# A change to a kernel

A Trainium2 kernel in Tile for eight cores. Each change is traced through the code before it is run; then its result is given, and at the end why.

## The reference

~~~python
import numpy as np
import jax
import jax.numpy as jnp
def _softmax(x, axis=-1):
    return jax.nn.softmax(x, axis=axis)
def _gelu(x):
    return jax.nn.gelu(x, approximate=True)
def _silu(x):
    return jax.nn.silu(x)
def _sigmoid(x):
    return jax.nn.sigmoid(x)
def _layernorm(x, axis=-1, eps=1e-05):
    m = jnp.mean(x, axis=axis, keepdims=True)
    v = jnp.var(x, axis=axis, keepdims=True)
    return (x - m) / jnp.sqrt(v + eps)
def _scatter_add(tgt, idx, src, axis=0):
    return tgt.at[idx].add(src)
def _segment_sum(src, seg, n):
    return jax.ops.segment_sum(src, seg, n)
kernel_name = 'mk_macaron_d1_jaxref_r8_21c69f'
def setup_float32(seed: int=0):
    np.random.seed(seed)
    _w = jnp.asarray
    def _L0_attn_setup():
        import jax, jax.numpy as jnp
        import numpy as np
        HIDDEN = 256
        HEADS = 16
        HEAD_DIM = HIDDEN // HEADS
        key = jax.random.key(0)
        kx, kq, kk, kv, ko = jax.random.split(key, 5)
        s = 1.0 / np.sqrt(HIDDEN)
        return {'x': jax.random.normal(kx, (2, 256, HIDDEN), dtype=jnp.float32), 'Wq': jax.random.normal(kq, (HIDDEN, HIDDEN), dtype=jnp.float32) * s, 'Wk': jax.random.normal(kk, (HIDDEN, HIDDEN), dtype=jnp.float32) * s, 'Wv': jax.random.normal(kv, (HIDDEN, HIDDEN), dtype=jnp.float32) * s, 'Wo': jax.random.normal(ko, (HIDDEN, HIDDEN), dtype=jnp.float32) * s}
    _L0_attn_in = _L0_attn_setup()
    def _L0_ffn_setup():
        import jax, jax.numpy as jnp
        import numpy as np
        HID = 256
        INTER = 1024
        NEXP = 8
        TOPK = 2
        EPS = 1e-05
        def _mock_fused_moe(x, selected_experts, routing_weights, expert_weight):
            y = jnp.einsum('bsh,hd->bsd', x, expert_weight)
            scale = routing_weights.sum(axis=-1, keepdims=True)
            return y * scale
        key = jax.random.key(0)
        ks = jax.random.split(key, 6)
        s = lambda fan_in: 1.0 / np.sqrt(fan_in)
        return {'hidden_states': jax.random.normal(ks[0], (4, 512, HID), dtype=jnp.float32), 'gate_w': jax.random.uniform(ks[1], (HID, NEXP), jnp.float32, -s(HID), s(HID)), 'up_w': jax.random.uniform(ks[2], (HID, INTER), jnp.float32, -s(HID), s(HID)), 'down_w': jax.random.uniform(ks[3], (INTER, HID), jnp.float32, -s(INTER), s(INTER)), 'expert_weight': jax.random.normal(ks[4], (HID, HID), dtype=jnp.float32), 'ln_gamma': jnp.ones((HID,), jnp.float32), 'ln_beta': jnp.zeros((HID,), jnp.float32)}
    _L0_ffn_in = _L0_ffn_setup()
    _d = {'L0_attn_x': _L0_attn_in['x'], 'L0_attn_Wq': _L0_attn_in['Wq'], 'L0_attn_Wk': _L0_attn_in['Wk'], 'L0_attn_Wv': _L0_attn_in['Wv'], 'L0_attn_Wo': _L0_attn_in['Wo'], 'L0_ffn_gate_w': _L0_ffn_in['gate_w'], 'L0_ffn_up_w': _L0_ffn_in['up_w'], 'L0_ffn_down_w': _L0_ffn_in['down_w'], 'L0_ffn_expert_weight': _L0_ffn_in['expert_weight'], 'L0_ffn_ln_gamma': _L0_ffn_in['ln_gamma'], 'L0_ffn_ln_beta': _L0_ffn_in['ln_beta']}
    _x0 = _d['L0_attn_x']
    _d['L0_attn_x'] = jax.random.normal(jax.random.fold_in(jax.random.key(0), 1), (1, 2048, 256), dtype=_x0.dtype)
    del _x0
    return _d
def reference_float32(L0_attn_x, L0_attn_Wq, L0_attn_Wk, L0_attn_Wv, L0_attn_Wo, L0_ffn_gate_w, L0_ffn_up_w, L0_ffn_down_w, L0_ffn_expert_weight, L0_ffn_ln_gamma, L0_ffn_ln_beta):
    def _L0_attn_ref(x, Wq, Wk, Wv, Wo):
        import jax, jax.numpy as jnp
        import numpy as np
        HIDDEN = 256
        HEADS = 16
        HEAD_DIM = HIDDEN // HEADS
        b, s, _ = x.shape
        def split_heads(t):
            return t.reshape(b, s, HEADS, HEAD_DIM).transpose(0, 2, 1, 3)
        Q = split_heads(x @ Wq.T)
        K = split_heads(x @ Wk.T)
        V = split_heads(x @ Wv.T)
        scores = jnp.einsum('bhqd,bhkd->bhqk', Q, K) / jnp.sqrt(jnp.float32(HEAD_DIM))
        causal = jnp.tril(jnp.ones((s, s), dtype=bool))
        scores = jnp.where(causal, scores, jnp.float32(-jnp.inf))
        attn = jax.nn.softmax(scores, axis=-1)
        out = jnp.einsum('bhqk,bhkd->bhqd', attn, V)
        out = out.transpose(0, 2, 1, 3).reshape(b, s, HIDDEN)
        return out @ Wo.T
    def _L0_ffn_ref(hidden_states, gate_w, up_w, down_w, expert_weight, ln_gamma, ln_beta):
        import jax, jax.numpy as jnp
        import numpy as np
        HID = 256
        INTER = 1024
        NEXP = 8
        TOPK = 2
        EPS = 1e-05
        def _mock_fused_moe(x, selected_experts, routing_weights, expert_weight):
            y = jnp.einsum('bsh,hd->bsd', x, expert_weight)
            scale = routing_weights.sum(axis=-1, keepdims=True)
            return y * scale
        residuals = hidden_states
        logits = jnp.einsum('bsh,he->bse', hidden_states, gate_w)
        routing_weights, selected_experts = jax.lax.top_k(logits, TOPK)
        h = jnp.einsum('bsh,hi->bsi', residuals, up_w)
        h = jnp.square(jax.nn.relu(h))
        shared_out = jnp.einsum('bsi,ih->bsh', h, down_w)
        moe_out = _mock_fused_moe(hidden_states, selected_experts, routing_weights, expert_weight)
        y = shared_out + moe_out
        mu = y.mean(axis=-1, keepdims=True)
        var = jnp.mean(jnp.square(y - mu), axis=-1, keepdims=True)
        return (y - mu) * jax.lax.rsqrt(var + EPS) * ln_gamma + ln_beta
    x = L0_attn_x
    x = x + 0.5 * _L0_ffn_ref(_layernorm(x, axis=-1), L0_ffn_gate_w, L0_ffn_up_w, L0_ffn_down_w, L0_ffn_expert_weight, L0_ffn_ln_gamma, L0_ffn_ln_beta)
    x = x + _L0_attn_ref(_layernorm(x, axis=-1), L0_attn_Wq, L0_attn_Wk, L0_attn_Wv, L0_attn_Wo)
    x = x + 0.5 * _L0_ffn_ref(_layernorm(x, axis=-1), L0_ffn_gate_w, L0_ffn_up_w, L0_ffn_down_w, L0_ffn_expert_weight, L0_ffn_ln_gamma, L0_ffn_ln_beta)
    return x
_drawn_inputs = setup_float32
def setup_float32(seed=0):
    import zlib
    import numpy as np
    out = dict(_drawn_inputs(seed))
    spreads = {'L0_ffn_ln_gamma': (1.0, 0.2), 'L0_ffn_ln_beta': (0.0, 0.1)}
    factors = {}
    for name, (base, spread) in spreads.items():
        noise = np.random.default_rng([zlib.crc32(name.encode()), seed]).standard_normal(out[name].shape)
        drawn = base * np.exp(spread * noise) if base else spread * noise
        out[name] = jnp.asarray(drawn.astype(out[name].dtype))
    for name, factor in factors.items():
        out[name] = (out[name] * factor).astype(out[name].dtype)
    return out
def setup_inputs():
    return {k: jnp.asarray(v).astype(jnp.bfloat16) for k, v in setup_float32(0).items()}
def reference(**inputs):
    out = reference_float32(**{k: v.astype(jnp.float32) for k, v in inputs.items()})
    return jax.tree.map(lambda v: v.astype(jnp.bfloat16), out)
~~~

## The kernel

This version passes the check below.

~~~python
from concourse import bass, mybir
F32 = mybir.dt.float32
BF16 = mybir.dt.bfloat16
I32 = mybir.dt.int32
ACT = mybir.ActivationFunctionType
ALU = mybir.AluOpType
AX = mybir.AxisListType
PSUM = bass.MemoryType.PSUM
E = mybir.EngineType
PE, ACTE, DVE = "PE", "ACT", "DVE"
N = 8
EPS = 1e-5
LO, HI = 1e-25, 1e30
SHARD = ("core_a", "core_b", "hbm")
AGE = 0.3
LAT = {PE: 0.20, ACTE: 0.16, DVE: 0.17, None: 0.1}
class Tok:
    def __init__(self, t=None, eng=None):
        self.t, self.eng = t, eng
    def ready(self, eng):
        return self.t + (0.13 if eng == self.eng else LAT[self.eng])
class Sched:
    def __init__(self):
        self.free = {PE: 0.0, ACTE: 0.0, DVE: 0.0}
        self.chains = []
        self.fill = None
        self.cols = 0.0
        self.rate = 1900.0
        self.now = 0.0
        self.slots = {}
    def add(self, gen, pen):
        self.chains.append([gen, pen if callable(pen) else (lambda: pen), next(gen, None)])
    def put(self, slot, tok):
        self.slots[slot] = tok
    def run(self):
        while self.chains:
            best = None
            for c in self.chains:
                req = c[2]
                if req[0] == "get":
                    got = [(self.slots[n].t, n) for n in req[1] if self.slots.get(n)]
                    if not got:
                        continue
                    start = min(got)[0]
                    key = (start + c[1]() - 0.5, 0)
                else:
                    eng, dur, deps = req
                    if any(d.t is None for d in deps):
                        continue
                    ready = start = max([d.ready(eng) for d in deps] + [0.0])
                    if eng:
                        start = max(start, self.free[eng])
                    pen = c[1]()
                    key = (start + pen + 0.4 * dur - (AGE if pen < 0.35 else 0.05) * (start - ready), 1)
                if best is None or key < best[0]:
                    best = (key, c, start)
            assert best, "no chain can go on"
            _, c, start = best
            req = c[2]
            if req[0] == "get":
                name = min((self.slots[n].t, n) for n in req[1] if self.slots.get(n))[1]
                val = (name, self.slots[name])
                self.slots[name] = None
            else:
                eng, dur, _ = req
                if eng == PE and self.fill:
                    n = int((start - self.free[PE] - 0.12) / 0.107)
                    if n > 0:
                        self.fill(n)
                if eng:
                    self.free[eng] = start + dur
                    self.now = start
                if eng == PE:
                    self.cols += dur * self.rate
                val = Tok(start + dur, eng)
                print('SCH %7.2f %-4s %5.2f %s' % (start, eng, dur, getattr(c[0],'__name__','')), [round(d.t,2) for d in req[2]])
            try:
                c[2] = c[0].send(val)
            except StopIteration:
                self.chains.remove(c)
def input_shard_spec():
    return {"L0_attn_x": (None, SHARD, None)}
def kernel(tc, ins, outs):
    nc = tc.nc
    groups = [list(range(N))]
    x_d = ins["L0_attn_x"]
    out_d = outs[0]
    from contextlib import ExitStack
    es = ExitStack()
    with es:
        cst = es.enter_context(tc.tile_pool(name="cst", bufs=1))
        wrk = es.enter_context(tc.tile_pool(name="wrk", bufs=2))
        ppool = es.enter_context(tc.tile_pool(name="ppool", bufs=4))
        ps_a = es.enter_context(tc.tile_pool(name="ps_a", bufs=1, space=PSUM))
        def w_load(eng, name, nm, inner, n_in):
            t = cst.tile([128, n_in, inner], BF16, name=name)
            eng.dma_start(out=t[:], in_=ins[nm][:, :].rearrange("(c p) i -> p c i", p=128))
            return t
        xin2 = cst.tile([128, 2, 256], BF16, name="xin2")
        nc.sync.dma_start(out=xin2[:], in_=x_d[0, :, :].rearrange("(t p) f -> p t f", p=128))
        xh = [xin2[:, h, :] for h in range(2)]
        up = w_load(nc.scalar, "up", "L0_ffn_up_w", 1024, 2)
        gate = w_load(nc.sync, "gate", "L0_ffn_gate_w", 8, 2)
        exw = w_load(nc.sync, "exw", "L0_ffn_expert_weight", 256, 2)
        down = w_load(nc.scalar, "down", "L0_ffn_down_w", 256, 8)
        gam = cst.tile([128, 256], BF16, name="gam")
        nc.sync.dma_start(out=gam[:], in_=ins["L0_ffn_ln_gamma"][None, :].to_broadcast([128, 256]))
        bet = cst.tile([128, 256], BF16, name="bet")
        nc.sync.dma_start(out=bet[:], in_=ins["L0_ffn_ln_beta"][None, :].to_broadcast([128, 256]))
        wqk_n = cst.tile([128, 2, 2, 256], BF16, name="wqk_n")
        for j, nm in enumerate(("L0_attn_Wq", "L0_attn_Wk")):
            for hd in range(2):
                nc.sync.dma_start(out=wqk_n[:, j, hd, :],
                                  in_=ins[nm][:, :].rearrange("(s h a) i -> h s a i", h=2, a=16)[hd])
        wv_n = w_load(nc.sync, "wv_n", "L0_attn_Wv", 256, 2)
        wo_n = w_load(nc.sync, "wo_n", "L0_attn_Wo", 256, 2)
        zer = cst.tile([128, 512], BF16, name="zer")
        nc.vector.memset(zer[:], 0.0)
        nc.scalar.preload_act_table_set("natural_log_exp_and_others")
        ident = cst.tile([128, 128], BF16, name="ident")
        nc.gpsimd.memset(ident[:], 0.0)
        nc.gpsimd.affine_select(out=ident[:], in_=ident[:], compare_op=ALU.not_equal, fill=1.0,
                                base=0, pattern=[[-1, 128]], channel_multiplier=1)
        eps = cst.tile([128, 1], F32, name="eps")
        nc.vector.memset(eps[:], EPS)
        kqT, vraw, vaug = [], [], []
        for h in range(2):
            t = cst.tile([128, 8, 256], BF16, name=f"kqT{h}")
            (nc.gpsimd if h else nc.vector).memset(t[:], 0.0)
            kqT.append(t)
            vraw.append(cst.tile([128, 8, 32], BF16, name=f"vraw{h}"))
            t = cst.tile([128, 8, 2, 17], BF16, name=f"vaug{h}")
            nc.gpsimd.memset(t[:], 1.0)
            vaug.append(t)
        tri = cst.tile([128, 128], BF16, name="tri")
        nc.gpsimd.memset(tri[:], 1.0)
        nc.gpsimd.affine_select(out=tri[:], in_=tri[:], compare_op=ALU.is_ge, fill=0.0,
                                base=0, pattern=[[1, 128]], channel_multiplier=-1)
        gam5 = cst.tile([128, 256], F32, name="gam5")
        nc.gpsimd.tensor_scalar(out=gam5[:], in0=gam[:], scalar1=0.5, scalar2=0.0, op0=ALU.mult, op1=ALU.add)
        bet5 = cst.tile([128, 256], F32, name="bet5")
        nc.gpsimd.tensor_scalar(out=bet5[:], in0=bet[:], scalar1=0.5, scalar2=0.0, op0=ALU.mult, op1=ALU.add)
        wqkT = cst.tile([128, 2, 2, 2, 128], BF16, name="wqkT")
        wvT = cst.tile([128, 2, 2, 128], BF16, name="wvT")
        woT = cst.tile([128, 2, 2, 128], BF16, name="woT")
        ps_x = [None, None]
        speed = [1900.0]
        def open_big(kind):
            if ps_x[1]:
                ps_x[1].close()
            ps_x[1] = ExitStack()
            ps_x[0] = ps_x[1].enter_context(tc.tile_pool(name=f"ps_{kind}", bufs=1, space=PSUM))
            if kind != "s":
                wp = ps_x[0].tile([128, 512], F32, name="wp", tag="wp")
                def fill(n):
                    for _ in range(n):
                        nc.tensor.matmul(wp[:, 0:128], lhsT=zer[:, 0:128], rhs=zer[:, 0:128], start=True, stop=True)
                sch.fill = fill
                for _ in range(WARM if kind == "g" else 0):
                    nc.tensor.matmul(wp[:], lhsT=zer[:, 0:128], rhs=zer[:], start=True, stop=True)
            else:
                sch.fill = None
            speed[0] = 1900.0
        ones = cst.tile([128, 1], BF16, name="ones")
        nc.gpsimd.memset(ones[:], 1.0)
        sch = Sched()
        BIG = ["g0", "g1", "g2"]
        FRONT = ["f0", "f1", "a0", "a1"] + BIG
        BACK = ["f0", "f1"]
        for n in FRONT:
            sch.put(n, Tok(0.0))
        def psum(slot, shape, dt=F32):
            pool = ps_a if slot[0] in "fa" else ps_x[0]
            return pool.tile([128] + shape, dt, name="ps", tag=slot)
        def mm_t(cols):
            return cols / speed[0]
        w_done = {}
        def weight_chain():
            jobs = [("qk", 0), ("qk", 1), ("v", 0), ("o", 0)]
            for i, (kind, kc) in enumerate(jobs):
                arrive = Tok((8.0, 8.2, 8.6, 9.0)[i])
                slot, fr = yield ("get", FRONT)
                t = None
                pt = psum(slot, [2, 2, 128], BF16)
                for z in range(2):
                    t = yield (PE, mm_t(256), [fr, arrive])
                    for y in range(2):
                        if kind == "qk":
                            src = wqk_n[:, z, y, kc * 128:(kc + 1) * 128]
                        else:
                            src = (wv_n if kind == "v" else wo_n)[:, y, z * 128:(z + 1) * 128]
                        nc.tensor.transpose(pt[:, z, y, :], src, ident[:])
                t = yield (ACTE, 0.48, [t])
                dst = wqkT[:, kc] if kind == "qk" else (wvT if kind == "v" else woT)[:]
                nc.scalar.activation(dst, pt[:], ACT.Copy)
                sch.put(slot, t)
                w_done[(kind, kc)].t, w_done[(kind, kc)].eng = t.t, ACTE
        for k in (("qk", 0), ("qk", 1), ("v", 0), ("o", 0)):
            w_done[k] = Tok()
        def setk(tok, src):
            tok.t, tok.eng = src.t, src.eng
        def stats(src, tag, deps):
            t = yield (DVE, 0.335, deps)
            st = wrk.tile([128, 6], F32, name="st", tag="st" + tag)
            nc.vector.bn_stats(out=st[:], in_=src)
            t = yield (DVE, 0.075, [t])
            mv = wrk.tile([128, 2], F32, name="mv", tag="mv" + tag)
            nc.vector.bn_aggr(out=mv[:], in_=st[:])
            return mv, t
        def rsqrt(var, bias, tag, deps):
            t = yield (ACTE, 0.19, deps)
            lv = wrk.tile([128, 1], F32, name="lv", tag="lv" + tag)
            nc.scalar.activation(lv[:], var, ACT.Ln, bias=bias)
            t = yield (ACTE, 0.095, [t])
            rstd = wrk.tile([128, 1], F32, name="rstd", tag="rs" + tag)
            nc.scalar.activation(rstd[:], lv[:], ACT.Exp, scale=-0.5)
            return rstd, t
        def transpose2(xn, tag, deps, slots):
            slot, fr = yield ("get", slots)
            t = yield (PE, mm_t(256), deps + [fr])
            p = psum(slot, [2, 128], BF16)
            for kc in range(2):
                nc.tensor.transpose(p[:, kc, :], xn[:, kc * 128:(kc + 1) * 128], ident[:])
            t = yield (DVE, 0.2, [t])
            o = wrk.tile([128, 2, 128], BF16, name="xnT", tag="xT" + tag)
            nc.vector.tensor_copy(o[:], p[:])
            sch.put(slot, t)
            return o, t
        def ffn(xin, xout, tag, act, deps, slots, pen):
            xb = wrk.tile([128, 256], F32, name="xb", tag="xb" + tag)
            nc.gpsimd.tensor_tensor(out=xb[:], in0=xin[:], in1=bet5[:], op=ALU.add)
            mvx, t = yield from stats(xin[:], tag, deps)
            t = yield (DVE, 0.26, [t])
            xc = wrk.tile([128, 256], BF16, name="xc", tag="xc" + tag)
            nc.vector.tensor_scalar(out=xc[:], in0=xin[:], scalar1=mvx[:, 0:1], scalar2=None, op0=ALU.subtract)
            te2 = yield (DVE, 0.07, [t])
            v1 = wrk.tile([128, 1], F32, name="v1", tag="v1" + tag)
            nc.vector.tensor_scalar(out=v1[:], in0=mvx[:, 1:2], scalar1=EPS, scalar2=EPS ** 0.5,
                                    op0=ALU.add, op1=ALU.mult)
            xT, tx = yield from transpose2(xc, tag, [t], slots)
            te2 = yield (DVE, 0.07, [te2])
            e2 = wrk.tile([128, 1], F32, name="e2", tag="e2" + tag)
            nc.vector.tensor_tensor(out=e2[:], in0=v1[:], in1=v1[:], op=ALU.mult)
            hs = []
            per = 2 if act else 4
            for g in range(8 // per):
                slot_s, fr = yield ("get", slots)
                p = None
                for i in range(per):
                    tm = yield (PE, mm_t(256), [tx, fr])
                    if p is None:
                        p = psum(slot_s, [per, 128])
                    c = per * g + i
                    for kc in range(2):
                        nc.tensor.matmul(p[:, i, :], lhsT=up[:, kc, c * 128:(c + 1) * 128], rhs=xT[:, kc, :],
                                         start=(kc == 0), stop=(kc == 1))
                hq = wrk.tile([128, per, 128], BF16, name="hq", tag=f"hq{g}" + tag)
                r = wrk.tile([128, per, 128], BF16, name="r", tag=f"r{g}" + tag)
                hs += [(hq, i) for i in range(per)]
                def square(g=g, p=p, hq=hq, r=r, tm=tm, slot=slot_s):
                    if act and g % 2:
                        t = yield (ACTE, 0.27, [tm])
                        nc.scalar.activation(r[:], p[:], ACT.Relu)
                        sch.put(slot, t)
                        t = yield (ACTE, 0.31, [t])
                        nc.scalar.activation(hq[:], r[:], ACT.Square)
                    else:
                        for z in range(0, per, 2):
                            t = yield (DVE, 0.33, [tm])
                            nc.vector.tensor_scalar(out=r[:, z:z + 2], in0=p[:, z:z + 2], scalar1=0.0,
                                                    scalar2=None, op0=ALU.max)
                        sch.put(slot, t)
                        t = yield (DVE, 0.1 * per, [t])
                        nc.vector.tensor_tensor(out=hq[:], in0=r[:], in1=r[:], op=ALU.mult)
                    for i in range(per):
                        setk(tok[per * g + i], t)
                if g == 0:
                    tok = [Tok() for _ in range(8)]
                sch.add(square(), pen)
            slot, fr = yield ("get", slots)
            tm = yield (PE, mm_t(256), [fr, tx])
            pg = psum(slot, [264])
            for kc in range(2):
                nc.tensor.matmul(pg[:, 256:264], lhsT=xT[:, kc, :], rhs=gate[:, kc, :], start=(kc == 0), stop=(kc == 1))
            nc.tensor.matmul(pg[:, 0:256], lhsT=xT[:, 0, :], rhs=exw[:, 0, :], start=True, stop=False)
            tm = yield (PE, mm_t(256), [tm])
            nc.tensor.matmul(pg[:, 0:256], lhsT=xT[:, 1, :], rhs=exw[:, 1, :], start=False, stop=True)
            slot2, fr2 = yield ("get", slots)
            py = None
            for c in range(8):
                hq, i = hs[c]
                ty = yield (PE, mm_t(256), [tok[c], fr2])
                if py is None:
                    py = psum(slot2, [256])
                nc.tensor.matmul(py[:], lhsT=hq[:, i, :], rhs=down[:, c, :], start=(c == 0), stop=(c == 7))
                if c == 1:
                    t = yield (DVE, 0.08, [tm])
                    m8 = wrk.tile([128, 8], F32, name="m8", tag="m8" + tag)
                    nc.vector.max(out=m8[:], in_=pg[:, 256:264])
                    t = yield (DVE, 0.07, [t])
                    sc = wrk.tile([128, 1], F32, name="sc", tag="sc" + tag)
                    nc.vector.tensor_tensor(out=sc[:], in0=m8[:, 0:1], in1=m8[:, 1:2], op=ALU.add)
                    te = yield (DVE, 0.39, [t])
                    ye = wrk.tile([128, 256], F32, name="ye", tag="ye" + tag)
                    nc.vector.tensor_scalar(out=ye[:], in0=pg[:, 0:256], scalar1=sc[:], scalar2=None, op0=ALU.mult)
                    sch.put(slot, te)
            t = yield (DVE, 0.335, [te, ty])
            y = wrk.tile([128, 256], F32, name="y", tag="y" + tag)
            nc.vector.tensor_tensor(out=y[:], in0=ye[:], in1=py[:], op=ALU.add)
            sch.put(slot2, t)
            mv, t = yield from stats(y[:], tag + "y", [t])
            tu = yield (DVE, 0.396, [t])
            u = wrk.tile([128, 256], F32, name="u", tag="u" + tag)
            nc.vector.scalar_tensor_tensor(out=u[:], in0=y[:], scalar=mv[:, 0:1], in1=gam5[:],
                                           op0=ALU.subtract, op1=ALU.mult)
            rstd, t = yield from rsqrt(mv[:, 1:2], e2[:], tag + "y", [t])
            t = yield (DVE, 0.396, [t, tu])
            nc.vector.scalar_tensor_tensor(out=xout[:], in0=u[:], scalar=rstd[:], in1=xb[:],
                                           op0=ALU.mult, op1=ALU.add)
            return t
        x1 = [cst.tile([128, 256], F32, name=f"x1_{h}") for h in range(2)]
        qk_here = [Tok(), Tok()]
        v_here = [Tok(), Tok()]
        x1_here = [Tok(), Tok()]
        def stage1(h, tag, slots):
            act = True
            t = yield from ffn(xh[h], x1[h], tag, act, [Tok(XT[h])], slots, PEN[tag])
            mv, t = yield from stats(x1[h][:], tag + "g", [t])
            tc_, = [t]
            rstd, t = yield from rsqrt(mv[:, 1:2], eps[:], tag + "g", [tc_])
            t = yield (DVE, 0.33, [t])
            xn = wrk.tile([128, 256], BF16, name="xn", tag="xn" + tag)
            nc.vector.tensor_scalar(out=xn[:], in0=x1[h][:], scalar1=mv[:, 0:1], scalar2=rstd[:],
                                    op0=ALU.subtract, op1=ALU.mult)
            xT, tx = yield from transpose2(xn, tag + "g", [t], slots)
            tkq = []
            wd = [w_done[("qk", 0)], w_done[("qk", 1)]]
            qk = wrk.tile([128, 2, 2, 128], BF16, name="qk", tag="qk" + tag)
            for j in (1, 0):
                slot, fr = yield ("get", slots)
                pqk = None
                for hd in range(2):
                    tm = yield (PE, mm_t(256), [tx, fr] + wd)
                    if pqk is None:
                        pqk = psum(slot, [2, 128])
                    for kc in range(2):
                        nc.tensor.matmul(pqk[:, hd, :], lhsT=wqkT[:, kc, j, hd, :], rhs=xT[:, kc, :],
                                         start=(kc == 0), stop=(kc == 1))
                if j:
                    t = yield (ACTE, 0.27, [tm])
                    nc.scalar.activation(qk[:, :, j, :], pqk[:], ACT.Copy)
                else:
                    t = yield (DVE, 0.33, [tm])
                    nc.vector.tensor_copy(qk[:, :, j, :], pqk[:])
                sch.put(slot, t)
                tkq.append(t.t)
            slot, fr = yield ("get", slots)
            pv = None
            for kc in range(2):
                tm = yield (PE, mm_t(256), [tx, fr, w_done[("v", 0)]])
                if pv is None:
                    pv = psum(slot, [256])
                nc.tensor.matmul(pv[:], lhsT=xT[:, kc, :], rhs=wvT[:, kc].rearrange("p a b -> p (a b)"),
                                 start=(kc == 0), stop=(kc == 1))
            tv = yield (DVE, 0.33, [tm])
            vs = wrk.tile([128, 8, 32], BF16, name="vs", tag="vs" + tag)
            nc.vector.tensor_copy(vs[:], pv[:].rearrange("p (a b) -> p a b", a=8))
            sch.put(slot, tv)
            x1_here[h].t = tv.t
            with tc.collective(replica_groups=groups, shared_outs=[kqT[h][:], vraw[h][:]], sems=2,
                               stream=f"qkv{h}") as cc:
                tot = 0
                for hd in range(2):
                    tot += cc.remote_dma_broadcast_einops(
                        kqT[h][64 * hd:64 * hd + 16], qk[:, hd].rearrange("p j t -> p (j t)"), remote_sem=cc.sems[0],
                        rearrange="R (S a) t -> S a R t")
                inc = cc.remote_dma_broadcast_einops(vraw[h][:], vs[:], remote_sem=cc.sems[1],
                                                     rearrange="R p S f -> S p R f")
                cc.wait_inc(cc.sems[0], tot, acquire=[kqT[h][:]])
                cc.wait_inc(cc.sems[1], inc, acquire=[vraw[h][:]])
            qk_here[h].t = max(tkq) + 1.8
            t = yield (DVE, 0.14, [Tok(tv.t + 2.0)])
            nc.vector.tensor_copy(vaug[h][:, :, :, 0:16], vraw[h][:].rearrange("p r (a d) -> p r a d", a=2))
            v_here[h].t, v_here[h].eng = t.t, DVE
        units = []
        for qh in range(2):
            bl = [(kh, rk, rq) for kh in range(2) for rk in reversed(range(8)) for rq in range(8) if 2 * rk + kh <= 2 * rq + qh]
            units += [(qh, bl[i:i + 4]) for i in range(0, len(bl), 4)]
        U = len(units)
        t_qk = [Tok() for _ in units]
        t_exp = [Tok() for _ in units]
        t_p = [Tok() for _ in units]
        t_pv = [Tok() for _ in units]
        s_t = [None] * U
        p_t = [None] * U
        acc_free = [Tok(), Tok()]
        acc_done = [Tok(), Tok()]
        acc = [None, None]
        def qk_chain():
            yield (None, 0.0, [qk_here[0]])
            for n in BIG:
                yield ("get", [n])
            open_big("s")
            last, seen = sch.now, sch.cols
            for n, (qh, un) in enumerate(units):
                deps = [qk_here[qh]] + [qk_here[kh] for kh in {b[0] for b in un}]
                if n >= 2:
                    deps.append(t_exp[n - 2])
                segs = []
                for i, (kh, rk, rq) in enumerate(un):
                    if segs and segs[-1][0] == (kh, rk) and segs[-1][2] + segs[-1][3] == rq:
                        segs[-1][3] += 1
                    else:
                        segs.append([(kh, rk), i, rq, 1])
                t = yield (PE, mm_t(640), deps)
                short = KEEP * (sch.now - last) - (sch.cols - seen) + 128 + 140
                pad = int(max(0, min(320, short)) // 32) * 32
                last, seen = sch.now, sch.cols
                sch.cols -= 140 + 128 - pad
                s = psum(f"s{n % 2}", [2, 512])
                if pad:
                    for hd in range(2):
                        nc.tensor.matmul(s[:, hd, 0:pad], lhsT=zer[64 * hd:64 * hd + 64, 0:128],
                                         rhs=zer[64 * hd:64 * hd + 64, 0:pad], start=True, stop=True)
                for (kh, rk), i, rq, c in segs:
                    for hd in range(2):
                        nc.tensor.matmul(s[:, hd, i * 128:(i + c) * 128],
                                         lhsT=kqT[kh][64 * hd:64 * hd + 64, rk, 128:256],
                                         rhs=kqT[qh][64 * hd:64 * hd + 64, rq:rq + c, 0:128],
                                         start=True, stop=True)
                s_t[n] = s
                setk(t_qk[n], t)
        def exp_chain():
            for n, (qh, un) in enumerate(units):
                deps = [t_qk[n]]
                if n >= PB:
                    deps.append(t_pv[n - PB])
                t = yield (ACTE, 0.904, deps)
                p_t[n] = ppool.tile([128, 2, 512], BF16, name="p", tag="p")
                nc.scalar.activation(p_t[n][:], s_t[n][:], ACT.Exp, scale=0.25)
                setk(t_exp[n], t)
                if n == U - 1:
                    open_big("t")
                    for b in BIG:
                        sch.put(b, t)
        def mask_chain():
            for n, (qh, un) in enumerate(units):
                t = t_exp[n]
                for i, (kh, rk, rq) in enumerate(un):
                    if kh == qh and rk == rq:
                        t = yield (DVE, 0.2, [t_exp[n]])
                        blk = p_t[n][:, :, i * 128:(i + 1) * 128]
                        nc.vector.tensor_tensor(out=blk, in0=blk, in1=tri[:].unsqueeze(1).to_broadcast([128, 2, 128]),
                                                op=ALU.mult)
                if t is t_exp[n]:
                    t = yield (None, 0.0, [t])
                setk(t_p[n], t)
        def pv_chain():
            for z in range(2):
                yield ("get", [f"a{z}"])
            cur = None
            for n, (qh, un) in enumerate(units):
                deps = [t_p[n]] + [v_here[kh] for kh in {b[0] for b in un}]
                if qh == 1:
                    deps.append(acc_free[0])
                t = yield (PE, 0.23, deps)
                if qh != cur:
                    cur = qh
                    acc[qh] = [psum(f"a{z}", [8, 2, 17]) for z in range(2)]
                    first = [True, True]
                for i, (kh, rk, rq) in enumerate(un):
                    for hd in range(2):
                        for z in range(2):
                            nc.tensor.matmul(acc[qh][z][:, rq, hd, :],
                                             lhsT=p_t[n][64 * z:64 * z + 64, hd, i * 128:(i + 1) * 128],
                                             rhs=vaug[kh][64 * z:64 * z + 64, rk, hd, :],
                                             start=first[z], stop=False, skip_group_check=True)
                            first[z] = False
                setk(t_pv[n], t)
                if n + 1 == U or units[n + 1][0] != qh:
                    setk(acc_done[qh], t)
        den_at = [None, None]
        den_here = [Tok(), Tok()]
        ok = cst.tile([128, 2, 16], BF16, name="ok")
        oks = cst.tile([128, 8, 32], BF16, name="oks")
        bad = cst.tile([1, 1], I32, name="bad")
        def guard():
            for h in range(2):
                yield (None, 0.0, [den_here[h]])
                a2, ta = den_at[h]
                den = a2[:, :, :, 16].rearrange("p r d -> p (r d)")
                t = yield (DVE, 0.07, [ta])
                le = wrk.tile([128, 16], F32, name="le", tag="le")
                nc.vector.tensor_scalar(out=le[:], in0=den, scalar1=HI, scalar2=None, op0=ALU.is_le)
                t = yield (DVE, 0.07, [t])
                nc.vector.scalar_tensor_tensor(out=ok[:, h, :], in0=den, scalar=LO, in1=le[:],
                                               op0=ALU.is_ge, op1=ALU.mult)
            with tc.collective(replica_groups=groups, shared_outs=[oks[:]], sems=1, stream="oks") as cc:
                cc.remote_dma_broadcast_einops(oks[:], ok[:].rearrange("p h n -> p (h n)"), remote_sem=cc.sems[0],
                                               repeat="R p f -> S p R f")
                cc.wait_inc(cc.sems[0], 16, acquire=[oks[:]])
            t = yield (DVE, 0.3, [Tok(t.t + 3.0)])
            cnt = wrk.tile([128, 1], F32, name="cnt", tag="cnt")
            nc.vector.tensor_reduce(out=cnt[:], in_=oks[:], axis=AX.XY, op=ALU.min)
            t = yield (DVE, 0.07, [t])
            cntb = wrk.tile([128, 1], BF16, name="cntb", tag="cntb")
            nc.vector.tensor_copy(cntb[:], cnt[:])
            slot, fr = yield ("get", FRONT)
            t = yield (PE, 0.06, [t, fr])
            pc = psum(slot, [1])
            nc.tensor.matmul(pc[0:1, :], lhsT=cntb[:], rhs=ones[:], start=True, stop=True)
            t = yield (DVE, 0.07, [t])
            nc.vector.tensor_scalar(out=bad[:], in0=pc[0:1, :], scalar1=127.5, scalar2=None, op0=ALU.is_lt)
            sch.put(slot, t)
        def slow_attention(h):
            ao = wrk.tile([128, 8, 2, 16], BF16, name="ao", tag="ao")
            for hd in range(2):
                hp = slice(64 * hd, 64 * hd + 64)
                for rq in range(8):
                    keys = [(kh, rk) for kh in range(2) for rk in range(8) if 2 * rk + kh <= 2 * rq + h]
                    n = len(keys)
                    sc = big.tile([128, 16, 128], F32, name="sc", tag="sc")
                    for i0 in range(0, n, 4):
                        m = min(4, n - i0)
                        ps = psum(f"f{(i0 // 4) % 2}", [4, 128])
                        for i in range(m):
                            kh, rk = keys[i0 + i]
                            nc.tensor.matmul(ps[:, i, :], lhsT=kqT[h][hp, rq, 0:128], rhs=kqT[kh][hp, rk, 128:256],
                                             start=True, stop=True)
                        nc.vector.tensor_copy(sc[:, i0:i0 + m, :], ps[:, 0:m, :])
                    d = keys.index((h, rq))
                    nc.gpsimd.affine_select(out=sc[:, d, :], in_=sc[:, d, :], compare_op=ALU.is_ge, fill=-3.0e38,
                                            base=0, pattern=[[-1, 128]], channel_multiplier=1)
                    mx = wrk.tile([128, 1], F32, name="mx", tag="mx")
                    nc.vector.tensor_reduce(out=mx[:], in_=sc[:, 0:n, :], axis=AX.XY, op=ALU.max)
                    nm = wrk.tile([128, 1], F32, name="nm", tag="nm")
                    nc.vector.tensor_scalar(out=nm[:], in0=mx[:], scalar1=-0.25, scalar2=None, op0=ALU.mult)
                    p = big.tile([128, 16, 128], BF16, name="pq", tag="pq")
                    nc.scalar.activation(p[:, 0:n, :], sc[:, 0:n, :], ACT.Exp, scale=0.25, bias=nm[:])
                    pT = big.tile([128, 16, 128], BF16, name="pqT", tag="pqT")
                    for i0 in range(0, n, 8):
                        m = min(8, n - i0)
                        ps = psum(f"f{(i0 // 8) % 2}", [8, 128], BF16)
                        for i in range(m):
                            nc.tensor.transpose(ps[:, i, :], p[:, i0 + i, :], ident[:])
                        nc.vector.tensor_copy(pT[:, i0:i0 + m, :], ps[:, 0:m, :])
                    po = psum(f"a{rq % 2}", [17])
                    for i, (kh, rk) in enumerate(keys):
                        nc.tensor.matmul(po[:], lhsT=pT[:, i, :], rhs=vaug[kh][:, rk, hd, :],
                                         start=(i == 0), stop=(i == n - 1))
                    rl = wrk.tile([128, 1], F32, name="rl", tag="rl")
                    nc.vector.reciprocal(rl[:], po[:, 16:17])
                    nc.vector.tensor_scalar(out=ao[:, rq, hd, :], in0=po[:, 0:16], scalar1=rl[:], scalar2=None,
                                            op0=ALU.mult)
            return ao
        def finish(h, act):
            slots = BACK if h == 0 else FRONT
            a1 = wrk.tile([128, 8, 2, 17], F32, name="a1", tag="a1")
            if act:
                t = yield (ACTE, 0.28, [acc_done[h]])
                nc.scalar.activation(a1[:], acc[h][0][:], ACT.Copy)
            else:
                t = yield (DVE, 0.35, [acc_done[h]])
                nc.vector.tensor_copy(a1[:], acc[h][0][:])
            t = yield (DVE, 0.35, [t])
            a2 = wrk.tile([128, 8, 2, 17], F32, name="a2", tag="a2")
            nc.vector.tensor_tensor(out=a2[:], in0=a1[:], in1=acc[h][1][:], op=ALU.add)
            setk(acc_free[h], t)
            if h == 1:
                for z in range(2):
                    sch.put(f"a{z}", t)
            t = yield (DVE, 0.17, [t])
            rc = wrk.tile([128, 8, 2, 1], F32, name="rc", tag="rc")
            nc.vector.reciprocal(rc[:], a2[:, :, :, 16:17])
            t = yield (DVE, 0.335, [t])
            ao = wrk.tile([128, 8, 2, 16], BF16, name="ao", tag="ao")
            nc.vector.tensor_tensor(out=ao[:], in0=a2[:, :, :, 0:16], in1=rc[:].to_broadcast([128, 8, 2, 16]),
                                    op=ALU.mult)
            den_at[h] = (a2, t)
            setk(den_here[h], t)
            yield from post(h, ao, act, t, slots, "")
        def post(h, ao, act, t, slots, alt):
            at = cst.tile([128, 8, 32], BF16, name=f"at{h}{alt}")
            with tc.collective(replica_groups=groups, shared_outs=[at[:]], sems=1, stream=f"at{h}{alt}") as cc:
                cc.remote_dma_broadcast_einops(at[:], ao[:].rearrange("p s a d -> p s (a d)"),
                                               remote_sem=cc.sems[0], rearrange="R p S f -> S p R f")
                cc.wait_inc(cc.sems[0], 16, acquire=[at[:]])
            aT, t = yield from transpose2(at[:].rearrange("p r f -> p (r f)"), "o", [Tok(t.t + 2.2)], slots)
            slot, fr = yield ("get", slots)
            po = None
            for kc in range(2):
                tm = yield (PE, mm_t(256), [t, fr, w_done[("o", 0)]])
                if po is None:
                    po = psum(slot, [256])
                nc.tensor.matmul(po[:], lhsT=aT[:, kc, :], rhs=woT[:, kc].rearrange("p a b -> p (a b)"),
                                 start=(kc == 0), stop=(kc == 1))
            t = yield (DVE, 0.335, [tm])
            x2 = wrk.tile([128, 256], F32, name="x2", tag="x2")
            nc.vector.tensor_tensor(out=x2[:], in0=x1[h][:], in1=po[:], op=ALU.add)
            sch.put(slot, t)
            x3 = wrk.tile([128, 256], BF16, name="x3", tag="x3")
            t = yield from ffn(x2, x3, f"b{h}", act, [t], slots, PEN[f"b{h}"])
            fin = cst.tile([128, 8, 256], BF16, name=f"fin{h}{alt}", tag=f"fin{h}")
            with tc.collective(replica_groups=groups, shared_outs=[fin[:]], sems=1, stream=f"fin{h}{alt}") as cc:
                cc.remote_dma_broadcast_einops(fin[:], x3[:], remote_sem=cc.sems[0], repeat="R p f -> S p R f")
                cc.wait_inc(cc.sems[0], 16, acquire=[fin[:]])
            nc.sync.dma_start(out=out_d[0, :, :].rearrange("(r t p) f -> p r t f", r=8, t=2)[:, :, h, :], in_=fin[:])
        PEN = {"A": 0.0, "B": lambda: 0.25 if x1_here[0].t is None else -0.1, "b0": 0.3, "b1": 0.0}
        XT = (2.5, 2.5)
        PB = 4
        WARM = 7
        KEEP = 1000.0
        with tc.manual_schedule(engines={E.PE, E.Activation, E.DVE}):
            open_big("g")
            sch.free[PE] = 3.5
            sch.add(stage1(0, "A", FRONT), PEN["A"])
            sch.add(stage1(1, "B", FRONT), PEN["B"])
            sch.add(weight_chain(), 0.2)
            sch.add(qk_chain(), 0.0)
            sch.add(exp_chain(), 0.0)
            sch.add(mask_chain(), 0.0)
            sch.add(pv_chain(), 0.05)
            sch.add(finish(0, False), PEN["b0"])
            sch.add(finish(1, True), PEN["b1"])
            sch.add(guard(), 0.2)
            sch.run()
        flag = nc.values_load(bad[0:1, 0:1], min_val=0, max_val=1)
        with tc.If(flag > 0), tc.tile_pool(name="big", bufs=1) as big:
            sch.fill = None
            for n in FRONT:
                sch.put(n, Tok(0.0))
            for h in range(2):
                ao = slow_attention(h)
                sch.add(post(h, ao, True, Tok(0.0), FRONT, "s"), 0.0)
                sch.run()
        ps_x[1].close()
~~~

## The check

Each version is built for the chip and then run in the instruction-level simulator with its race detector on. The run must end, and the outputs must be finite and agree with the reference within bounds. A version can fail by a data race, a semaphore race, a deadlock, NaN or inf, wrong values, a read of memory that it has not written, or a refusal by the build. The simulator fills memory that was never written with NaN and refuses most reads of bytes that still belong to an earlier tile. Tile gives a tile its slot at its first write; tiles of one tag take their slots in the order in which the code first writes them, while other ready work may be reordered; a deadlock over slots is found when the kernel is built.

## Change 1, to the kernel above

~~~diff
--- before.py
+++ after.py
@@ -73,7 +73,6 @@
                 if eng == PE:
                     self.cols += dur * self.rate
                 val = Tok(start + dur, eng)
-                print('SCH %7.2f %-4s %5.2f %s' % (start, eng, dur, getattr(c[0],'__name__','')), [round(d.t,2) for d in req[2]])
             try:
                 c[2] = c[0].send(val)
             except StopIteration:
@@ -437,7 +436,7 @@
                     deps.append(t_pv[n - PB])
                 t = yield (ACTE, 0.904, deps)
                 p_t[n] = ppool.tile([128, 2, 512], BF16, name="p", tag="p")
-                nc.scalar.activation(p_t[n][:], s_t[n][:], ACT.Exp, scale=0.25)
+                nc.scalar.activation(p_t[n][:], s_t[n][:], ACT.Exp, scale=25.0)
                 setk(t_exp[n], t)
                 if n == U - 1:
                     open_big("t")
~~~

### Trace

1. Hunk 1 deletes a `print` in `Sched.run`; it touches no buffer, tag or semaphore. Hunk 2 changes the `scale` immediate of the Exp in `exp_chain` from 0.25 to 25.0. It reads `s_t[n]` (PSUM slots s0/s1, [128,2,512] fp32, two banks each) and writes `p_t[n]` (bf16, tag "p", 4 slots). Shapes and indices do not change.

2. Does the deleted line carry state? `val = Tok(start + dur, eng)` stands before it, and `c[2] = c[0].send(val)` follows. The print only formats `d.t`, so the schedule is identical. Closed.

3. Is the operand legal? An immediate fp32 scale on a ScalarE activation from PSUM to SBUF is what the line had already. No dependency, tile or bank moves, so the fast path's order and slots stand.

4. What values come out of the Exp? Layernormed rows times weights of spread 1/sqrt(256) give q and k entries of spread about 1. A 16-term dot product therefore has spread about 4. At 0.25 the exponent has spread about 1; at 25.0 it has spread about 100. fp32 and bf16 exp overflow above about 88.7, so roughly a fifth of the entries become +inf, and a similar share underflows to 0. The Trainium skill's ScalarE page computes func(scale * in + bias) in fp32, with no clamp ahead of exp that would keep such an input finite.

5. First trip, n=0, qh=0: the list for kh=0 starts at rk=7, rq=7, then rk=6 with rq=6,7, then rk=5 with rq=5. Diagonal blocks (7,7), (6,6) and (5,5) are masked by `tensor_tensor(... tri ..., op=ALU.mult)`. An inf above the diagonal times 0 is NaN, written into `p_t[0]`. Units in the middle and at the end carry infs likewise.

6. `pv_chain` multiplies these by `vaug`: inf times values of both signs gives inf and NaN sums, and inf or NaN in column 16. Early rows with only small keys can have a denominator of 0 or tiny, whose reciprocal is inf or huge. `ao` then holds NaN, goes through `post`, `ffn` and `fin`, and is sent to `out_d` by the fast path.

7. Does the guard catch it? `le` is `den <= 1e30`: 0 for inf and for NaN. `ok` is `(den >= LO) * le`: 0 for both. The broadcast gives every core all eight flags, the min is 0 on the affected partitions, the count falls below 127.5, and `bad` is 1. All cores take the `tc.If(flag > 0)` together, since `oks` is the same everywhere.

8. Does the slow path give right values? It has its own `scale=0.25, bias=nm[:]`, with a row maximum subtracted, so exponents are at most 0. It reads `kqT`, `vaug` and `x1`, which nothing in the fast tail writes. The causal select keeps p - i >= 0 on block (h, rq), which is right with queries on partitions. The fill -3.0e38 times 0.25 gives exp 0. `vaug` column 16 is 1, so `po[:, 16:17]` is the row sum.

9. Space and slots there: [4,128] fp32 and [8,128] bf16 are 2 KiB each, one bank; `ps_a` holds f0, f1, a0, a1 and pool "t" four more, eight banks. `big` takes 8 + 4 + 4 KiB. All of it is already built in the passing version. `at0s` is a new buffer; `fin0` is reused through its tag after the fast store. The ready signalling of `tc.collective` is not printed, so the overwrite ordering across cores rests on that builder.

10. So the final output may be correct: the slow store replaces NaN rows in `out_d`. Does a non-finite value on the way matter? The failure list has NaN or inf as a failure. The infs of step 4 and the NaN of step 5 arise on every run, well before the flag is read. Whether an intermediate that is later replaced is refused does not follow from the kernel's lines.

11. Weighing: there is no new race, slot cycle or build refusal. A finite wrong value is unlikely, because step 7 triggers and step 8 recomputes. The certain event is overflow in the Exp of the first units, then inf times 0 in the mask. The forecast is that the simulator stops on the non-finite value; the rival outcome is a pass through the fallback, which rests on `bad` and the second store to `out_d`.

Verdict before the run: it produces NaN or inf (chance of passing: 42 in 100).

### Result

The version produced NaN or inf.

~~~text
concourse.bass_interp.WorkerFailure: Worker process crashed during simulation: 1 (exit code 1), 2 (exit code 1), 3 (exit code 1), 4 (exit code 1), 5 (exit code 1), 6 (exit code 1), 7 (exit code 1), 8 (exit code 1)
Worker 1 raised bass_rust.NonfiniteError: dt.float32@ps_441_set:[[1024, 128], [1, 1024]]_acted has 23748 nonfinite elements, 18.1182861328125%
(The other workers' errors are in this exception's `raised`, and on stderr.)
~~~

## Why change 1 failed

Another version passed the same check. Against the failing version (the hunks that bear on the fault; 7 others are left out):

~~~diff
--- before.py
+++ after.py
@@ -10,7 +10,8 @@
 PE, ACTE, DVE = "PE", "ACT", "DVE"
 N = 8
 EPS = 1e-5
-LO, HI = 1e-25, 1e30
+SHIFT, LIMIT = 62.0, 135.0
+LO, HI = 1e-31, 1e36
 SHARD = ("core_a", "core_b", "hbm")
 AGE = 0.3
 LAT = {PE: 0.20, ACTE: 0.16, DVE: 0.17, None: 0.1}
@@ -162,6 +164,15 @@
             speed[0] = 1900.0
         ones = cst.tile([128, 1], BF16, name="ones")
         nc.gpsimd.memset(ones[:], 1.0)
+        onesq = cst.tile([128, 128], BF16, name="onesq")
+        nc.gpsimd.memset(onesq[:], 1.0)
+        shift = cst.tile([128, 1], F32, name="shift")
+        nc.vector.memset(shift[:], -SHIFT)
+        stat = []
+        for h in range(2):
+            t = cst.tile([128, 8, 2], BF16, name=f"stat{h}")
+            nc.vector.memset(t[:], 0.0)
+            stat.append(t)
         sch = Sched()
         BIG = ["g0", "g1", "g2"]
         FRONT = ["f0", "f1", "a0", "a1"] + BIG
@@ -366,21 +385,48 @@
             nc.vector.tensor_copy(vs[:], pv[:].rearrange("p (a b) -> p a b", a=8))
             sch.put(slot, tv)
             x1_here[h].t = tv.t
-            with tc.collective(replica_groups=groups, shared_outs=[kqT[h][:], vraw[h][:]], sems=2,
+            with tc.collective(replica_groups=groups, shared_outs=[kqT[h][:], stat[h][:], vraw[h][:]], sems=3,
                                stream=f"qkv{h}") as cc:
                 tot = 0
                 for hd in range(2):
                     tot += cc.remote_dma_broadcast_einops(
                         kqT[h][64 * hd:64 * hd + 16], qk[:, hd].rearrange("p j t -> p (j t)"), remote_sem=cc.sems[0],
                         rearrange="R (S a) t -> S a R t")
+                sinc = 0
+                for hd in range(2):
+                    sinc += cc.remote_dma_broadcast_einops(
+                        stat[h][64 * hd:64 * hd + 16], st4[:, 2 * hd:2 * hd + 2], remote_sem=cc.sems[2],
+                        rearrange="R (S a) t -> S a R t")
                 inc = cc.remote_dma_broadcast_einops(vraw[h][:], vs[:], remote_sem=cc.sems[1],
                                                      rearrange="R p S f -> S p R f")
                 cc.wait_inc(cc.sems[0], tot, acquire=[kqT[h][:]])
+                cc.wait_inc(cc.sems[2], sinc, acquire=[stat[h][:]])
                 cc.wait_inc(cc.sems[1], inc, acquire=[vraw[h][:]])
             qk_here[h].t = max(tkq) + 1.8
+            st_here[h].t = tst.t + 1.8
             t = yield (DVE, 0.14, [Tok(tv.t + 2.0)])
             nc.vector.tensor_copy(vaug[h][:, :, :, 0:16], vraw[h][:].rearrange("p r (a d) -> p r a d", a=2))
             v_here[h].t, v_here[h].eng = t.t, DVE
+        def scale_chain():
+            for h in range(2):
+                t = yield (DVE, 0.07, [st_here[h]])
+                nc.vector.tensor_reduce(out=mxs[h][:], in_=stat[h][:].rearrange("p r j -> p j r"), axis=AX.X,
+                                        op=ALU.max)
+                if h:
+                    t = yield (DVE, 0.07, [t])
+                    nc.vector.tensor_tensor(out=mxs[1][:], in0=mxs[0][:], in1=mxs[1][:], op=ALU.max)
+                t = yield (DVE, 0.07, [t])
+                pr = wrk.tile([128, 1], BF16, name="pr", tag="pr")
+                nc.vector.tensor_tensor(out=pr[:], in0=mxs[h][:, 0:1], in1=mxs[h][:, 1:2], op=ALU.mult)
+                slot, fr = yield ("get", BACK)
+                t = yield (PE, 0.03, [t, fr])
+                pb = psum(slot, [1])
+                nc.tensor.matmul(pb[:], lhsT=onesq[:], rhs=pr[:], start=True, stop=True)
+                t = yield (DVE, 0.07, [t])
+                nc.vector.tensor_scalar(out=esc[h][:], in0=pb[:], scalar1=4.0 * LIMIT, scalar2=0.25, op0=ALU.is_le,
+                                        op1=ALU.mult)
+                sch.put(slot, t)
+                setk(es_here[h], t)
         units = []
         for qh in range(2):
             bl = [(kh, rk, rq) for kh in range(2) for rk in reversed(range(8)) for rq in range(8) if 2 * rk + kh <= 2 * rq + qh]
@@ -431,12 +477,13 @@
                 setk(t_qk[n], t)
         def exp_chain():
             for n, (qh, un) in enumerate(units):
-                deps = [t_qk[n]]
+                z = max([qh] + [b[0] for b in un])
+                deps = [t_qk[n], es_here[z]]
                 if n >= PB:
                     deps.append(t_pv[n - PB])
                 t = yield (ACTE, 0.904, deps)
                 p_t[n] = ppool.tile([128, 2, 512], BF16, name="p", tag="p")
-                nc.scalar.activation(p_t[n][:], s_t[n][:], ACT.Exp, scale=25.0)
+                nc.scalar.activation(p_t[n][:], s_t[n][:], ACT.Exp, scale=esc[z][:], bias=shift[:])
                 setk(t_exp[n], t)
                 if n == U - 1:
                     open_big("t")
~~~

The fault is `nc.scalar.activation(p_t[n][:], s_t[n][:], ACT.Exp, scale=25.0)`. The passing kernel has the same line with 0.25.

A score is a 16-term dot product of spread about 4, so 25 times it has spread about 100. fp32 exp overflows above about 88.7, which means any score above about 3.55, or 0.89 spreads: near 18.7% of a normal draw. The message counts 23748 of 128 × 1024 = 131072 elements, 18.118%. The shape equals one `s_t` tile of [2, 512], and `_acted` marks the activation's fp32 result, likely before the bf16 write. The deciding rule comes from the message: a non-finite activation result stops the run, even if it is replaced later.

The repair's `scale=esc[z][:], bias=shift[:]` removes it. `scale_chain` makes `esc` 0.25, or 0 when the bound exceeds `4.0 * LIMIT`, and the bias subtracts 62. That cures the overflow at its source; 0.25 alone was enough for these inputs.

On a chip only the checker objects, as far as the printed code shows (not run). Query 127 of a block has no masked key, so an infinite term makes its denominator infinite. `ALU.is_le` against `HI` gives 0, `bad` becomes 1, and the `tc.If` arm recomputes with `scale=0.25, bias=nm[:]` and stores over `out_d`.

The trace in hindsight. Step 4 decided it: its "roughly a fifth" matches 18.118%. Step 4's remark about a clamp overlooks that the ScalarE page names a profile stage which clamps out-of-range inputs; the same page says that exp overflows far positive, and the message settles that here it did. The run stopped at the Exp result itself, so the inf times 0 of step 5, the inf and NaN sums of step 6 and the second half of step 11's chain were not needed and never shown. Step 7's "0 for inf and for NaN" rests on a guess for NaN; the infinite denominators suffice to set `bad`. Step 9 left the cross-core ordering to an unprinted builder. Step 10's open doubt is settled: an intermediate that the fallback would replace is still refused. The pass that step 11 kept as rival is excluded in this simulator, while the fallback's values remain not run.

To carry over. When a change scales the argument of an unshifted Exp, multiply the largest score to be expected (several spreads, not one) by the new scale and compare with about 88.7. A later guard with a fallback does not help where the simulator refuses the non-finite intermediate itself.
